# A change to a kernel

A Trainium2 kernel in raw Bass. Each change is traced through the code before it is run; then its result is given, and at the end why.

## The inputs

From the reference program:

~~~python
kernel_name = 'mk_decoder_postln_d2_seqx_r4_eb6af3'
~~~

The reference program's inputs, by name, type and shape:

~~~text
x: float32 [16, 256, 256]
ctx_1024: float32 [16, 256, 256]
mask_1x1xSxS2_ik0: int32 [1, 1, 256, 256]
L0_attn_ln1_g: float32 [256]
L0_attn_ln1_b: float32 [256]
L0_attn_ln2_g: float32 [256]
L0_attn_ln2_b: float32 [256]
L0_attn_tm_k: float32 [256]
L0_attn_tm_v: float32 [256]
L0_attn_tm_r: float32 [256]
L0_attn_time_decay: float32 [256]
L0_attn_time_first: float32 [256]
L0_attn_Wk: float32 [256, 256]
L0_attn_Wv: float32 [256, 256]
L0_attn_Wr: float32 [256, 256]
L0_attn_Wo: float32 [256, 256]
L0_attn_fm_k: float32 [256]
L0_attn_fm_r: float32 [256]
L0_attn_Fk: float32 [1024, 256]
L0_attn_Fr: float32 [256, 256]
L0_attn_Fv: float32 [256, 1024]
L0_xattn_w_q: float32 [256, 256]
L0_xattn_b_q: float32 [256]
L0_xattn_w_k: float32 [256, 256]
L0_xattn_b_k: float32 [256]
L0_xattn_w_v: float32 [256, 256]
L0_xattn_b_v: float32 [256]
L0_xattn_w_o: float32 [256, 256]
L0_xattn_b_o: float32 [256]
L0_ffn_router_w: float32 [7, 256]
L0_ffn_w_gate: float32 [7, 256, 1024]
L0_ffn_w_up: float32 [7, 256, 1024]
L0_ffn_w_down: float32 [7, 1024, 256]
L0_ffn_sw_gate: float32 [1, 256, 1024]
L0_ffn_sw_up: float32 [1, 256, 1024]
L0_ffn_sw_down: float32 [1, 1024, 256]
L1_attn_Wq: float32 [256, 256]
L1_attn_gq: float32 [256]
L1_attn_bq: float32 [256]
L1_attn_Wk: float32 [256, 256]
L1_attn_gk: float32 [256]
L1_attn_bk: float32 [256]
L1_attn_Wv: float32 [256, 256]
L1_attn_gv: float32 [256]
L1_attn_bv: float32 [256]
L1_attn_Wp: float32 [256, 256]
L1_attn_bp: float32 [256]
L1_xattn_Wq: float32 [256, 256]
L1_xattn_bq: float32 [256]
L1_xattn_Wk: float32 [256, 256]
L1_xattn_bk: float32 [256]
L1_xattn_Wv: float32 [256, 256]
L1_xattn_bv: float32 [256]
L1_xattn_Wo: float32 [256, 256]
L1_xattn_bo: float32 [256]
L1_ffn_gate_w: bfloat16 [32, 256]
L1_ffn_bias: float32 [32]
L1_ffn_W1: bfloat16 [32, 256, 128]
L1_ffn_W3: bfloat16 [32, 256, 128]
L1_ffn_W2: bfloat16 [32, 128, 256]
L1_ffn_sw1: bfloat16 [128, 256]
L1_ffn_sw3: bfloat16 [128, 256]
L1_ffn_sw2: bfloat16 [256, 128]
~~~

## The kernel

This version passes the check below. Parts that the changes do not touch are left out, as marked.

~~~python
from contextlib import ExitStack
import numpy as np
import concourse.bass as bass
from concourse import mybir
F32 = mybir.dt.float32
BF16 = mybir.dt.bfloat16
F32R = mybir.dt.float32r
I32 = mybir.dt.int32
U32 = mybir.dt.uint32
ALU = mybir.AluOpType
ACT = mybir.ActivationFunctionType
AX = mybir.AxisListType
P = 128
B, S, D = 16, 256, 256
N = B * S
KC = D // P
TB = S // P
U = 2
STEPS = B // U
NBLK = N // P
HEADS, DH = 16, 16
HPC = P // DH
QUADS = HEADS // 4
F = 1024
FC = F // P
E0, K0 = 7, 2
E0P = 8
# ... lines 28 to 37 stand in the diff
NEG = -1e30
EXP_MAX = 80.0
SCALE = 1.0 / DH ** 0.5
FAR = float(1 << 17)
DVE_STEPS = [25, 41]
# ... lines 43 to 48 left out
class Steps:
    def __init__(self, eng, sem, i, per):
        self.eng, self.sem, self.base, self.n, self.per = eng, sem, i * per, 0, per
    def mark(self, ins):
        self.n += 1
        ins.then_inc(self.sem, 1)
        return self.n
    def after(self, n):
        self.eng.wait_ge(self.sem, self.base + n)
    def do(self, ins):
        self.after(self.mark(ins))
    def close(self):
        assert self.n == self.per, (self.n, self.per)
class Store:
    def __init__(self):
        self.stage_sems = []
    def semaphore(self, nc, name):
        self.stage_sems.append(nc.alloc_semaphore(name=name))
        return self.stage_sems[-1]
# ... lines 68 to 76 left out
def seq(u, i):
    return U * i + u
# ... lines 79 to 83 left out
def setup_stage(nc, st, d):
    with ExitStack() as ctx:
        selrow = ctx.enter_context(nc.sbuf_tensor("setup_selrow", [P, HEADS, P], F32))
        loaded = st.semaphore(nc, "consts_loaded")
        zeroed = st.semaphore(nc, "consts_zeroed")
        shaped = st.semaphore(nc, "consts_shaped")
        padded = st.semaphore(nc, "slots_zeroed")
        decay = st.semaphore(nc, "decay_ready")
        block = ctx.enter_context(nc.Block())
        @block.sync
        def _(sp):
            sp.dma_start(st.vecs[:], d["vecs"]).then_inc(loaded, 16)
# ... lines 96 to 111 stand in the diff
            pool.memset(st.ident[:], 0.0).then_inc(zeroed, 1)
            pool.memset(st.lower[:], 1.0).then_inc(zeroed, 1)
            pool.memset(st.ones[:], 1.0).then_inc(zeroed, 1)
            pool.memset(st.hmask[:], 1.0).then_inc(zeroed, 1)
            pool.memset(selrow[:], 1.0).then_inc(zeroed, 1)
            pool.memset(st.eps[:], EPS).then_inc(zeroed, 1)
            pool.memset(st.blk[:], SCALE).then_inc(zeroed, 1)
            pool.memset(st.neghalf[:], -0.5).then_inc(zeroed, 1)
            pool.iota(st.iota[:], pattern=[[1, E1]], base=0, channel_multiplier=0,
                      allow_small_or_imprecise_dtypes=True).then_inc(zeroed, 1)
            pool.iota(st.base1[:], pattern=[[CAP1, E1]], base=0, channel_multiplier=0,
# ... lines 123 to 135 left out
            blk = st.blk[:].rearrange("p (h r) -> p h r", r=DH)
            pool.affine_select(out=blk, in_=blk, compare_op=ALU.is_ge, fill=0.0, base=0,
                               pattern=[[-DH, HPC], [0, DH]], channel_multiplier=1).then_inc(shaped, 1)
            pool.wait_ge(shaped, 6)
            pool.affine_select(out=blk, in_=blk, compare_op=ALU.is_ge, fill=0.0, base=DH - 1,
# ... lines 141 to 146 left out
        @block.scalar
        def _(act):
            act.wait_ge(loaded, 32)
            n = 2 * VECS.index("L0_attn_time_decay")
            act.activation(st.w[:], st.vecs[:, n:n + KC], ACT.Exp).then_inc(decay, 1)
        @block.vector
        def _(dve):
            dve.memset(st.macc0[:], 0.0).then_inc(decay, 1)
            dve.memset(st.macc1[:], 0.0).then_inc(decay, 1)
            dve.wait_ge(decay, 3)
            dve.wait_ge(zeroed, 11)
            dve.tensor_scalar(st.w[:], st.w[:], -1.0, None, ALU.mult).then_inc(decay, 1)
            dve.wait_ge(decay, 4)
def pool_rstd(pool, st, var, rstd, u, var_ready, rstd_ready, eps_added, count):
    pool.wait_ge(var_ready, count)
    pool.tensor_tensor(rstd[:, u, :], var[:, u, :, 1], st.eps[:, 0:TB], ALU.add).then_inc(eps_added, 1)
    pool.wait_ge(eps_added, count)
    pool.tensor_tensor(rstd[:, u, :], rstd[:, u, :], st.neghalf[:, 0:TB], ALU.pow).then_inc(rstd_ready, 1)
def dve_stats(dve, st, steps, x, stats, var, u, var_ready):
# ... lines 166 to 168 left out
    dve.sem_inc(st.dve_passed, 1)
    dve.bn_aggr(var[:, u, 0, :], stats[:, u, 0, :])
    dve.bn_aggr(var[:, u, 1, :], stats[:, u, 1, :]).then_inc(var_ready, 1)
# ... lines 172 to 176 left out
def rwkv_stage(nc, st, d):
    with ExitStack() as ctx:
        def sb(name, shape, dt=F32):
            return ctx.enter_context(nc.sbuf_tensor("rw_" + name, shape, dt))
        def sem(name):
            return st.semaphore(nc, "rw_" + name)
# ... lines 183 to 204 left out
        stats = [sb(f"stats{n}", [P, U, TB, 6]) for n in range(3)]
        var = [sb(f"var{n}", [P, U, TB, 2]) for n in range(3)]
        rstd = [sb(f"rstd{n}", [P, U, TB]) for n in range(3)]
# ... lines 208 to 211 left out
        x_loaded = [sem(f"x_loaded{u}") for u in range(U)]
        var_ready = [sem(f"var{n}_ready") for n in range(3)]
        rstd_ready = [sem(f"rstd{n}_ready") for n in range(3)]
        eps_added = [sem(f"eps{n}_added") for n in range(3)]
# ... lines 216 to 226 left out
        block = ctx.enter_context(nc.Block())
# ... lines 228 to 241 left out
        def _(sp):
            for u in range(U):
                sp.dma_start(x[:, u], xv[:, TB * u:TB * u + TB, :]).then_inc(x_loaded[u], 16)
            for t, n in ((wk, "L0_attn_Wk"), (wv, "L0_attn_Wv"), (wr, "L0_attn_Wr"), (wo, "L0_attn_Wo"),
                         (fk, "L0_attn_Fk"), (fr, "L0_attn_Fr"), (fv, "L0_attn_Fv")):
                sp.dma_start(t[:], col(d[n])).then_inc(w_loaded, 16)
            with sp.Fori(0, STEPS - 1) as i:
                for u in range(U):
                    sp.wait_ge(x_free, seq(u, i) + 1)
                    sp.dma_start(x[:, u], xv[:, bass.ds(TB * seq(u, i + 1), TB), :]).then_inc(x_loaded[u], 16)
        @block.gpsimd
        def _(pool):
            def rstd_of(u, i, n):
                pool_rstd(pool, st, var[n], rstd[n], u, var_ready[n], rstd_ready[n], eps_added[n], seq(u, i) + 1)
            def half(p, d, a, n):
                on(d, rstd_of, 1)
                on(n, rstd_of, 0)
                on(d, rstd_of, 2)
            all_halves(pool, half)
        @block.tensor
        def _(pe):
# ... lines 263 to 325 left out
        def _(act):
# ... lines 327 to 364 left out
        def _(dve):
# ... lines 366 to 372 left out
            def stats1(u, i, s):
                dve.wait_ge(x_loaded[u], 16 * i + 16)
                dve_stats(dve, st, s, x[:, u], stats[0], var[0], u, var_ready[0])
            def normal1(u, i):
                dve.wait_ge(rstd_ready[0], seq(u, i) + 1)
                dve_normalize(dve, nrm[:, u], x[:, u], var[0], rstd[0], u).then_inc(norm1, 1)
# ... lines 379 to 442 left out
            def normal2(u, i):
                dve.wait_ge(rstd_ready[1], seq(u, i) + 1)
                dve_normalize(dve, nrm[:, u], x2[:, u], var[1], rstd[1], u).then_inc(norm2, 1)
            def channel_blend(u, i, s):
# ... lines 447 to 449 left out
                dve.sem_inc(x_free, 1)
            def add_channel(u, i, s):
# ... lines 452 to 454 left out
                dve.sem_inc(kv_taken, 1)
# ... lines 456 to 458 left out
            def normal3(u, i):
                dve.wait_ge(rstd_ready[2], seq(u, i) + 1)
# ... lines 461 to 476 left out
            dve.sem_inc(kv_taken, 1)
            all_halves(dve, half)
            dve.wait_ge(x1_ready, B)
def xattn_stage(nc, st, d, layer):
# ... lines 481 to 488 left out
    with ExitStack() as ctx:
        def sb(name, shape, dt=F32):
            return ctx.enter_context(nc.sbuf_tensor(pre + name, shape, dt))
        def sem(name):
            return st.semaphore(nc, pre + name)
# ... lines 494 to 513 left out
        xn = sb("xn", [P, TB, D])
        stats = sb("stats", [P, U, TB, 6])
        var = sb("var", [P, U, TB, 2])
        rstd = sb("rstd", [P, U, TB])
# ... lines 518 to 530 left out
        dst = sb("dst", [P, U, TB, topk], U32)
        if masked:
            count, tiles, first = sb("count", [P, E0P]), sb("tiles", [P, E0P]), sb("first", [P, E0P])
# ... lines 534 to 538 left out
        ps = ctx.enter_context(nc.psum_tensor(pre + "ps", [P, U, 4, 512], F32))
# ... lines 540 to 555 left out
        varr, rstdr, epsr, xn_ready = sem("var_ready"), sem("rstd_ready"), sem("eps_added"), sem("xn_ready")
        rt_ready, rT_ready, lg_ready = sem("rt_ready"), sem("rT_ready"), sem("lg_ready")
        earg_ready, e_ready = sem("earg_ready"), sem("e_ready")
        hit_ready, pos_ready, dst_ready = sem("hit_ready"), sem("pos_ready"), sem("dst_ready")
        kept, xn_free = sem("kept"), sem("xn_free")
        sent = sem("rows_sent")
        stored = sem("rows_stored")
        a_steps, d_steps = sem("dve_query_steps"), sem("dve_output_steps")
# ... lines 564 to 570 stand in the diff
        def quad(q, u, j):
            return q[:, u, j // 2, 4 * (j % 2):4 * (j % 2) + 4]
        def all_halves(eng, half):
            half((0, 0), None, (1, 0))
            with eng.Fori(0, STEPS - 1) as i:
                half((1, i), (0, i), (0, i + 1))
                half((0, i + 1), (1, i), (1, i + 1))
            half((1, STEPS - 1), (0, STEPS - 1), None)
            half(None, (1, STEPS - 1), None)
        @block.sync
        def _(sp):
            for u in range(U):
                sp.dma_start(cx[:, u], ctx_v[:, :, S * u:S * u + S]).then_inc(cx_loaded[u], 16)
            for t, n in ((wq, wq_n), (wk, wk_n), (wv, wv_n), (wo, wo_n)):
                sp.dma_start(t[:], col(d[n])).then_inc(w_loaded, 16)
            sp.dma_start(rows[:], d["rows"][first_row:first_row + 2, :].partition_broadcast(P)).then_inc(w_loaded, 16)
            if masked:
                sp.dma_start(mi[:, 0], d["mask"].rearrange("(t p) k -> p t k", p=P)).then_inc(mask_loaded, 16)
                sp.dma_start(mi[:, 1], d["mask_t"].rearrange("(t p) k -> p t k", p=P)).then_inc(mask_loaded, 16)
                sp.wait_ge(preset, 3)
                sp.dma_start(wg[:, :, 0:experts], col(d["L0_ffn_router_w"])).then_inc(w_loaded, 16)
            else:
                sp.dma_start(wg_bf[:], col(d["L1_ffn_gate_w"])).then_inc(w_loaded, 16)
            def load(u, i):
                sp.wait_ge(qkv_ready, seq(u, i - 1) + 1)
                sp.dma_start(cx[:, u], ctx_v[:, :, bass.ds(S * seq(u, i), S)]).then_inc(cx_loaded[u], 16)
            def store(u, i):
                sp.wait_ge(xn_ready, seq(u, i) + 1)
                sp.dma_start(shared_v[:, bass.ds(TB * seq(u, i), TB), :], xn[:]).then_inc(stored, 16)
            with sp.Fori(1, STEPS) as i:
                for u in range(U):
                    load(u, i)
                    if not masked:
                        store(u, i - 1)
            if not masked:
                for u in range(U):
                    store(u, STEPS - 1)
        @block.gpsimd
        def _(pool):
            def rows_in(u, i):
                pool.tensor_copy(xin[:, u], st.res[:, bass.ds(TB * seq(u, i), TB), :]).then_inc(xin_ready, 1)
# ... lines 612 to 618 left out
            def normalized(u, i):
                pool.wait_ge(xn_ready, seq(u, i) + 1)
                pool.sem_inc(st.pool_passed, 1)
            def rows_out(u, i):
                here = bass.ds(TB * seq(u, i), TB)
                pool.tensor_copy(st.res[:, here, :], xn[:]).then_inc(kept, 1)
            def slots_out(u, i):
                here = bass.ds(TB * seq(u, i), TB)
                pool.wait_ge(dst_ready, seq(u, i) + 2)
                pool.sem_inc(st.pool_passed, 1)
# ... lines 629 to 632 left out
                else:
                    pool.tensor_copy(st.slot1[:, here, :], dst[:, u]).then_inc(kept, 1)
# ... lines 635 to 641 left out
            def slots_sent(u, i):
                if not masked:
                    pool.wait_ge(sent, 16 * TB * topk * (seq(u, i) + 1))
                    pool.wait_ge(stored, 16 * (seq(u, i) + 1))
                pool.wait_ge(kept, (4 if masked else 3) * (seq(u, i) + 1))
                pool.sem_inc(xn_free, 1)
            pool.sem_inc(xn_free, 1)
# ... lines 649 to 662 left out
        def _(pe):
# ... lines 664 to 751 left out
            def turn_rows(u, i):
                pe.wait_ge(xn_ready, seq(u, i) + 1)
                turn(bank(u, 2), xn).then_inc(rt_ready, 1)
# ... lines 755 to 810 left out
        def _(act):
# ... lines 812 to 876 left out
        def _(dve):
# ... lines 878 to 894 left out
            dve.sem_inc(dst_ready, 1)
# ... lines 896 to 901 left out
            def masked_queries(u, i):
# ... lines 903 to 911 left out
                dve.sem_inc(ql_ready, 1)
# ... lines 913 to 934 left out
            def normalize(u, i):
                dve.wait_ge(rstdr, seq(u, i) + 1)
                dve.wait_ge(xn_free, seq(u, i) + 1)
                dve_normalize(dve, xn, y[:, u], var, rstd, u).then_inc(xn_ready, 1)
            def choose(u, i, s):
# ... lines 940 to 950 left out
                dve.sem_inc(st.dve_passed, 1)
# ... lines 952 to 954 left out
                dve.sem_inc(st.dve_passed, 1)
# ... lines 956 to 1070 left out
def moe0_stage(nc, st, d):
    with ExitStack() as ctx:
        def sb(name, shape, dt=F32):
            return ctx.enter_context(nc.sbuf_tensor("m0_" + name, shape, dt))
        def sem(name):
            return st.semaphore(nc, "m0_" + name)
# ... lines 1077 to 1079 left out
        idx = sb("idx", [P, TB, K0], U32)
# ... lines 1081 to 1090 left out
        hi_ready, w_ready = sem("w_hi_ready"), sem("w_ready")
        padded, idx_ready, scattered = sem("slots_padded"), sem("idx_ready"), sem("rows_scattered")
        x_ready, t_ready, xh_ready, xl_ready = sem("x_ready"), sem("t_ready"), sem("xh_ready"), sem("xl_ready")
        gu_ready, silu_ready, h_ready = sem("gu_ready"), sem("silu_ready"), sem("h_ready")
        down_done, y_taken, y_stored = sem("down_done"), sem("y_taken"), sem("y_stored")
        steps = sem("dve_steps")
        block = ctx.enter_context(nc.Block())
# ... lines 1098 to 1116 left out
        def _(sp):
            def pad(row):
                sp.dma_start(rows(st.xs0, row), st.zero[:].unsqueeze(1).to_broadcast([P, TB, D])).then_inc(padded, 16)
            def pad_behind(e):
                pad(sp.value_load(st.end0[0:1, e:e + 1], min_val=0, max_val=TILES0_MAX * S))
            total = all_tiles(sp)
            for e in range(0, E0, 2):
                pad_behind(e)
            sp.wait_ge(padded, 16 * len(range(0, E0, 2)))
            for e in range(1, E0, 2):
                pad_behind(e)
            pad(total * S)
            sp.sem_inc(y_stored, 1)
            sp.wait_ge(t_ready, TILES_SHARED)
            sp.wait_ge(scattered, 16 * TB * K0 * TILES_SHARED)
            sp.dma_start(x[:], rows(st.xs0, 0)).then_inc(x_ready, 16)
            with sp.Fori(0, total) as j:
                sp.wait_ge(t_ready, TILES_SHARED + j + 1)
                sp.dma_start(x[:], rows(st.xs0, (j + 1) * S)).then_inc(x_ready, 16)
                sp.wait_ge(y_taken, TILES_SHARED + j + 2)
                sp.dma_start(rows(st.ys0, j * S), y[:]).then_inc(y_stored, 16)
            sp.wait_ge(y_stored, 16 * total + 1)
            sp.sem_inc(st.sp_passed, 1)
        @block.gpsimd
        def _(pool):
            def split(e, b, free):
                pool.wait_ge(down_done, free)
                pool.wait_ge(raw_loaded, 16 * 3 * (e + 1))
                pool.sem_inc(st.pool_passed, 1)
# ... lines 1146 to 1151 left out
            def split_lo(e, b, n):
                pool.wait_ge(hi_ready, 3 * e + n + 1)
                pool.tensor_tensor(w_lo[:, b, n], raw[:, n], w_hi[:, b, n].bitcast(F32), ALU.subtract).then_inc(w_ready, 1)
            def send(t):
                pool.tensor_copy(x[:], st.res[:, bass.ds(TB * t, TB), :]).then_inc(x_ready, 16)
                pool.tensor_copy(idx[:], st.slot0[:, bass.ds(TB * t, TB), :]).then_inc(idx_ready, 1)
                pool.wait_ge(idx_ready, t + 1)
                pool.wait_ge(x_ready, 16 * (t + 1))
                if isinstance(t, int) and t == 0:
                    pool.wait_ge(padded, 16 * (E0 + 1))
                pool.sem_inc(st.pool_passed, 1)
                for n in range(TB):
                    for j in range(K0):
                        pool.indirect_dma_start(
                            out=st.xs0, out_offset=bass.IndirectOffsetOnAxis(ap=idx[:, n, j:j + 1], axis=0),
                            in_=x[:, n, :], in_offset=None).then_inc(scattered, 16)
                pool.wait_ge(scattered, 16 * TB * K0 * (t + 1))
            def send_next(t):
                pool.wait_ge(t_ready, t)
                pool.sem_inc(st.pool_passed, 1)
# ... lines 1172 to 1189 left out
        def _(pe):
# ... lines 1191 to 1227 left out
            def expert(e, b, more):
                first, count = tiles_of(pe, e)
                pe.wait_ge(w_ready, 3 * (e + 1))
                pe.sem_inc(st.pe_passed, 1)
# ... lines 1232 to 1235 left out
        def _(act):
            load_raw(act, 0, shared_loaded)
            for n in range(3):
                act.wait_ge(shared_loaded[n], 16)
                act.activation(w_hi[:, 0, n], raw[:, n], ACT.Copy).then_inc(first_hi, 1)
            def part(t):
                act.wait_ge(t_ready, t + 1)
                act.activation(x_hi[:], xp[:], ACT.Copy).then_inc(xh_ready, 1)
            def tile(t):
                for m in range(FC):
                    act.wait_ge(gu_ready, FC * t + m + 1)
                    act.activation(sg[:, m % 4, :], gu[:, m % 4, 0, :], ACT.Silu).then_inc(silu_ready, 1)
                part(t + 1)
            part(0)
            act.wait_ge(first_lo, 3)
            load_raw(act, 1, 3 * [raw_loaded])
            with act.Fori(0, TILES_SHARED) as t:
                tile(t)
            def expert(e, b, more):
                first, count = tiles_of(act, e)
                if more:
                    act.wait_ge(w_ready, 3 * (e + 1))
                    act.sem_inc(st.act_passed, 1)
                    load_raw(act, e + 2, 3 * [raw_loaded])
                with act.Fori(0, count) as k:
                    tile(TILES_SHARED + first + k)
            over_experts(act, expert)
        @block.vector
        def _(dve):
            dve.sem_inc(y_taken, 1)
# ... lines 1266 to 1286 left out
            def expert(e, b, more):
                first, count = tiles_of(dve, e)
                with dve.Fori(0, count) as k:
                    hidden(TILES_SHARED + first + k)
                    dve.wait_ge(y_stored, 16 * (first + k) + 1)
                    dve.tensor_copy(y[:], yp[:, :, 0:D]).then_inc(y_taken, 1)
            over_experts(dve, expert)
def attn1_stage(nc, st, d):
    with ExitStack() as ctx:
        def sb(name, shape, dt=F32):
            return ctx.enter_context(nc.sbuf_tensor("a1_" + name, shape, dt))
        def sem(name):
            return st.semaphore(nc, "a1_" + name)
# ... lines 1300 to 1304 left out
        yr = sb("yr", [P, U, TB, K0, D])
        idx = sb("idx", [P, U, TB, K0], U32)
        xn = sb("xn", [P, U, TB, D])
# ... lines 1308 to 1316 left out
        stats = sb("stats", [P, U, TB, 6])
        var = sb("var", [P, U, TB, 2])
        rstd = sb("rstd", [P, U, TB])
# ... lines 1320 to 1323 left out
        yr_loaded = [sem(f"yr_loaded{u}") for u in range(U)]
        idx_ready, summed = sem("idx_ready"), sem("summed")
        varr, rstdr, epsr, xn_ready = sem("var_ready"), sem("rstd_ready"), sem("eps_added"), sem("xn_ready")
# ... lines 1327 to 1333 left out
        steps, steps2 = sem("dve_steps"), sem("dve_steps2")
        block = ctx.enter_context(nc.Block())
        @block.sync
        def _(sp):
            sp.dma_start(rows[:], d["rows"][len(ROWS) - 1:, :].partition_broadcast(P)).then_inc(w_loaded, 16)
            for t, n in zip(w + [wp], ("L1_attn_Wq", "L1_attn_Wk", "L1_attn_Wv", "L1_attn_Wp")):
                sp.dma_start(t[:], col(d[n])).then_inc(w_loaded, 16)
        @block.gpsimd
        def _(pool):
            def gather(i, u, start):
                pool.tensor_copy(idx[:, u], st.slot0[:, bass.ds(TB * U * i + TB * u, TB), :]).then_inc(idx_ready, 1)
                pool.wait_ge(idx_ready, start)
                pool.sem_inc(st.pool_passed, 1)
                for t in range(TB):
                    for j in range(K0):
                        pool.indirect_dma_start(
                            out=yr[:, u, t, j, :], out_offset=None, in_=st.ys0,
                            in_offset=bass.IndirectOffsetOnAxis(ap=idx[:, u, t, j:j + 1], axis=0)).then_inc(yr_loaded[u], 16)
            for u in range(U):
                gather(0, u, u + 1)
            with pool.Fori(0, STEPS - 1) as i:
                for u in range(U):
                    pool_rstd(pool, st, var, rstd, u, varr, rstdr, epsr, U * i + u + 1)
                for u in range(U):
                    pool.wait_ge(summed, U * i + u + 1)
                    pool.sem_inc(st.pool_passed, 1)
# ... lines 1360 to 1370 left out
        def _(pe):
# ... lines 1372 to 1377 left out
            with pe.Fori(0, STEPS) as i:
                for u in range(U):
                    pe.wait_ge(xn_ready, U * i + u + 1)
                    turn(bank(u, 0), xn[:, u]).then_inc(t_ready, 1)
# ... lines 1382 to 1390 left out
            pe.wait_ge(kept, B + 1)
# ... lines 1392 to 1419 left out
        def _(act):
            act.sem_inc(kept, 1)
            with act.Fori(0, STEPS) as i:
# ... lines 1423 to 1425 left out
                for u in range(U):
                    act.wait_ge(proj_ready, U * i + u + 1)
                    act.sem_inc(st.act_passed, 1)
# ... lines 1429 to 1432 left out
            act.wait_ge(kept, B + 1)
# ... lines 1434 to 1447 left out
        def _(dve):
            with dve.Fori(0, STEPS) as i:
                s = Steps(dve, steps, i, U * 7)
                for u in range(U):
                    blk = TB * U * i + TB * u
                    dve.wait_ge(yr_loaded[u], 16 * TB * K0 * (i + 1))
# ... lines 1454 to 1460 left out
                    dve.sem_inc(summed, 1)
                    dve_stats(dve, st, s, acc[:, u], stats, var, u, varr)
                for u in range(U):
                    dve.wait_ge(rstdr, U * i + u + 1)
                    s.mark(dve_normalize(dve, xn[:, u], acc[:, u], var, rstd, u))
                    s.after(s.n)
                    dve.sem_inc(st.dve_passed, 1)
                    dve.tensor_copy(st.res[:, bass.ds(TB * U * i + TB * u, TB), :], xn[:, u]).then_inc(xn_ready, 1)
                for u in range(U):
                    dve.wait_ge(kept, U * i + u + 2)
                    dve.sem_inc(st.dve_passed, 1)
# ... lines 1472 to 1476 left out
            dve.wait_ge(counted, B)
# ... lines 1478 to 1492 left out
            dve.sem_inc(out_ready, 1)
            with dve.Fori(0, STEPS) as i:
                s = Steps(dve, steps2, i, U * 4)
# ... lines 1496 to 1500 left out
                for u in range(U):
                    s.mark(dve.tensor_tensor(xn[:, u], st.res[:, bass.ds(TB * U * i + TB * u, TB), :],
                                             rows[:].to_broadcast([P, TB, D]), ALU.add))
                for u in range(U):
                    dve.wait_ge(vv_ready, U * i + u + 1)
                    dve.tensor_tensor(vvb[:, u], bank(u, 1)[:, :, 0:P],
                                      st.blk[:].unsqueeze(1).to_broadcast([P, KC, P]), ALU.mult).then_inc(vvb_ready, 1)
                for u in range(U):
                    dve.wait_ge(y_ready, U * i + u + 1)
                    s.after(s.n)
                    s.do(dve.tensor_tensor(xn[:, u], xn[:, u], bank(u, 3), ALU.add))
                    dve_stats(dve, st, s, xn[:, u], stats, var, u, var2)
                for u in range(U):
                    dve.wait_ge(rstd2, U * i + u + 1)
                    dve_normalize(dve, st.res[:, bass.ds(TB * U * i + TB * u, TB), :], xn[:, u], var, rstd,
# ... lines 1516 to 1522 stand in the diff
        def sem(name):
            return st.semaphore(nc, "m1_" + name)
        w1_all = sb("w1_all", [P, E1 + 1, KC, I1], BF16)
        w3_all = sb("w3_all", [P, E1 + 1, KC, I1], BF16)
        w2_all = sb("w2_all", [P, E1 + 1, D], BF16)
# ... lines 1528 to 1535 left out
        ps = ctx.enter_context(nc.psum_tensor("m1_ps", [P, U, 4, 512], F32))
        def bank(u, n):
            return ps[:, u, n, :].rearrange("p (a b) -> p a b", a=2)
        first_loaded, pair_loaded = sem("first_loaded"), sem("pair_loaded")
        w_ready, w2_ready = sem("w_ready"), sem("w2_ready")
        x_loaded, y_stored = [sem(f"x_loaded{u}") for u in range(U)], [sem(f"y_stored{u}") for u in range(U)]
# ... lines 1542 to 1548 stand in the diff
        def tile_rows(dram, t):
            return dram[bass.ds(S * t, S), :].rearrange("(n p) c -> p n c", p=P)
        @block.sync
        def _(sp):
            w1v = d["L1_ffn_W1"].rearrange("e (k p) n -> p e k n", p=P)
            w3v = d["L1_ffn_W3"].rearrange("e (k p) n -> p e k n", p=P)
            w2v = d["L1_ffn_W2"].rearrange("e p n -> p e n")
            def load_weights(e, n, loaded):
                for k in range(KC):
                    sp.dma_start(w1_all[:, bass.ds(e, n), k, :], w1v[:, bass.ds(e, n), k, :]).then_inc(loaded, 16)
                    sp.dma_start(w3_all[:, bass.ds(e, n), k, :], w3v[:, bass.ds(e, n), k, :]).then_inc(loaded, 16)
                sp.dma_start(w2_all[:, bass.ds(e, n), :], w2v[:, bass.ds(e, n), :]).then_inc(loaded, 16)
            def load_pair(i):
                sp.wait_ge(pair_loaded, 16 * LOADS * (i - EARLY) + 1)
                load_weights(U * i, U, pair_loaded)
            for u in range(U):
                sp.dma_start(x[:, u], tile_rows(st.xs1, u)).then_inc(x_loaded[u], 16)
                sp.sem_inc(y_stored[u], 1)
# ... lines 1567 to 1594 stand in the diff
                pool.tensor_copy(w1[:, u], w1_all[:, bass.ds(e, 1)].squeeze(1)).then_inc(w_ready, 1)
                pool.tensor_copy(w3[:, u], w3_all[:, bass.ds(e, 1)].squeeze(1)).then_inc(w_ready, 1)
            def used(i, u):
                pool.wait_ge(gu_ready, seq(u, i - 1) + 1)
                pool.sem_inc(st.pool_passed, 1)
            pool.wait_ge(first_loaded, 2 * 16 * LOADS)
            for u in range(U):
                widen(u, u)
            with pool.Fori(1, EARLY) as i:
                for u in range(U):
                    used(i, u)
                    widen(seq(u, i), u)
            with pool.Fori(EARLY, routed_pairs) as i:
                pool.wait_ge(pair_loaded, 16 * LOADS * (i - EARLY + 1) + 1)
# ... lines 1609 to 1618 stand in the diff
                pe.wait_ge(x_loaded[u], 16 * (i + 1))
                for t in range(TB):
                    for c in range(KC):
                        ins = pe.transpose(bank(u, 0)[:, c, t * P:t * P + P], x[:, u, t, c * P:c * P + P], st.ident[:])
                ins.then_inc(t_ready, 1)
            def gate_up(i, u):
                pe.wait_ge(xl_ready, seq(u, i) + 1)
                pe.wait_ge(w_ready, 2 * (seq(u, i) + 1))
# ... lines 1627 to 1644 left out
            with pe.Fori(0, pairs - 1) as i:
# ... lines 1646 to 1651 left out
            gate_up(pairs - 1, 1)
            for u in range(U):
                down(pairs - 1, u)
        @block.scalar
        def _(act):
            act.sem_inc(y_ready, U)
# ... lines 1658 to 1663 left out
            def output(i, u):
                act.wait_ge(down_done, seq(u, i) + 1)
                act.wait_ge(y_stored[u], 16 * i + 1)
                act.activation(y[:, u], bank(u, 2), ACT.Copy).then_inc(y_ready, 1)
            def widen_down(e, u):
                act.activation(w2[:, u], w2_all[:, bass.ds(e, 1)].squeeze(1), ACT.Copy).then_inc(w2_ready, 1)
# ... lines 1670 to 1684 left out
            with act.Fori(0, EARLY - 1) as i:
                step_pair(i, (seq(0, i + 1), seq(1, i + 1)))
            with act.Fori(EARLY - 1, routed_pairs - 1) as i:
                act.wait_ge(pair_loaded, 16 * LOADS * (i - EARLY + 2) + 1)
                step_pair(i, (seq(0, i + 1), seq(1, i + 1)))
            with act.Fori(routed_pairs - 1, pairs - 1) as i:
                step_pair(i, (E1, E1))
# ... lines 1692 to 1697 stand in the diff
                dve.wait_ge(xh_ready, seq(u, i) + 1)
                dve.tensor_tensor(x_lo[:, u], bank(u, 0), x_hi[:, u].bitcast(F32), ALU.subtract).then_inc(xl_ready, 1)
            def hidden(i, u):
                s = Steps(dve, steps, seq(u, i), 2)
                dve.wait_ge(silu_ready, seq(u, i) + 1)
                s.do(dve.tensor_tensor(h[:, u, :], sg[:, u, :], bank(u, 1)[:, 1, :], ALU.mult))
                s.do(dve.tensor_copy(h_hi[:, u, :], h[:, u, :]))
                dve.tensor_tensor(h_lo[:, u, :], h[:, u, :], h_hi[:, u, :].bitcast(F32), ALU.subtract).then_inc(h_ready, 1)
                s.close()
            for u in range(U):
                low(0, u)
            hidden(0, 0)
            with dve.Fori(0, pairs - 1) as i:
                low(i + 1, 0)
                hidden(i, 1)
# ... lines 1713 to 1784 stand in the diff
                    for j in range(K1):
                        for t in range(TB):
                            n_sum = s.mark(dve.scalar_tensor_tensor(sh[:, u, t, :], yr[:, u, t, j, :],
                                                                    st.gate1[:, bass.ds(blk + t, 1), j:j + 1].squeeze(1),
                                                                    sh[:, u, t, :], ALU.mult, ALU.add))
# ... lines 1790 to 1796 stand in the diff
def xattn0_stage(nc, st, d):
# ... lines 1798 to 1804 stand in the diff
        def sb(name, shape, dt=F32):
            return ctx.enter_context(nc.sbuf_tensor(name, shape, dt))
        def dram(name, shape):
            return nc.dram_tensor(name, shape, F32, kind="Internal").ap()
        st.res = sb("res", [P, NBLK, D])
        st.vecs = sb("vecs", [P, KC * len(VECS)])
        st.ebias = sb("ebias", [P, E1])
        st.zero = sb("zero", [P, D])
        st.ident = sb("ident", [P, P])
        st.identb = sb("identb", [P, P], BF16)
        st.lower = sb("lower", [P, P], BF16)
        st.ones = sb("ones", [P, P], BF16)
        st.hmask = sb("hmask", [P, HPC])
        st.selrow = sb("selrow", [P, HEADS, P], F32R)
        st.eps = sb("eps", [P, 8])
        st.dve_passed = ctx.enter_context(nc.semaphore("dve_passed"))
        st.act_passed = ctx.enter_context(nc.semaphore("act_passed"))
        st.sp_passed = ctx.enter_context(nc.semaphore("sp_passed"))
        st.pe_passed = ctx.enter_context(nc.semaphore("pe_passed"))
        st.pool_passed = ctx.enter_context(nc.semaphore("pool_passed"))
        st.consts_ready = ctx.enter_context(nc.semaphore("consts_ready"))
        st.blk = sb("blk", [P, P])
        st.neghalf = sb("neghalf", [P, 8])
        st.iota = sb("iota", [P, E1])
        st.base1 = sb("base1", [P, E1])
        st.w = sb("w", [P, KC])
        st.macc0 = sb("macc0", [P, U, E0P], BF16)
        st.macc1 = sb("macc1", [P, U, E1], BF16)
        st.slot0 = sb("slot0", [P, NBLK, K0], U32)
        st.gate0 = sb("gate0", [P, NBLK, K0])
        st.slot1 = sb("slot1", [P, NBLK, K1], U32)
        st.gate1 = sb("gate1", [P, NBLK, K1])
        st.expert0 = sb("expert0", [P, NBLK, K0])
        st.rank0 = sb("rank0", [P, NBLK, K0])
        st.tile0 = sb("tile0", [P, E0P], I32)
# ... lines 1840 to 1850 stand in the diff
      "L1_xattn_Wq", "L1_xattn_Wk", "L1_xattn_Wv", "L1_ffn_gate_w", "L0_xattn_w_o", "L1_xattn_Wo"]
def kernel(**inputs):
    import numpy as _np
    import concourse.bacc as _bacc
    from concourse import mybir as _mybir
# ... lines 1856 to 1858 left out
    arrays["x"] = a["x"].reshape(N, D)
    arrays["ctx"] = _np.ascontiguousarray(a["ctx_1024"].reshape(N, D).T)
# ... lines 1861 to 1872 left out
    d = {n: nc.dram_tensor("in_" + n, v.shape, _mybir.dt.from_np(v.dtype), kind="ExternalInput").ap()
         for n, v in arrays.items()}
    out = nc.dram_tensor("out", (N, D), F32, kind="ExternalOutput").ap()
    decoder(nc, d, out)
    r = _run(nc, [{"in_" + n: v for n, v in arrays.items()}], core_ids=[0])
    return r.results[0]["out"].reshape(B, S, D)
~~~

## The check

Each version is built for the chip and then run in the instruction-level simulator with its race detector on. The run must end, and the outputs must be finite and agree with the reference within bounds. A version can fail by a data race, a semaphore race, a deadlock, NaN or inf, wrong values, a read of memory that it has not written, or a refusal by the build. The simulator fills memory that was never written with NaN and refuses most reads of bytes that still belong to an earlier tile.

## Change 1, to the kernel above

~~~diff
--- before.py
+++ after.py
@@ -28,10 +28,9 @@
 TILES_SHARED = N // S
 E1, K1, I1 = 32, 4, 128
 CAP1 = 2 * (2 * 512) * K1 // E1
-SHARED1 = E1 * CAP1
-DUMP1 = SHARED1 + N
-ROWS1 = DUMP1 + S
-TILES1 = (SHARED1 + N) // S
+SLOTS1 = E1 * CAP1
+DUMP1 = SLOTS1
+TILES1 = (SLOTS1 + N) // S
 TILES0_MIN = N * K0 // S
 TILES0_MAX = TILES0_MIN + E0
 EPS = 1e-5
@@ -96,16 +95,16 @@
             sp.dma_start(st.ebias[:], d["L1_ffn_bias"].partition_broadcast(P)).then_inc(loaded, 16)
             sp.wait_ge(loaded, 32)
             sp.wait_ge(zeroed, 1)
-            for r in range(0, SHARED1, 8 * P):
-                n = min(8 * P, SHARED1 - r)
+            for r in range(0, SLOTS1, 8 * P):
+                n = min(8 * P, SLOTS1 - r)
                 sp.dma_start(st.xs1[r:r + n, :].rearrange("(n p) c -> p n c", p=P),
                              st.zero[:].unsqueeze(1).to_broadcast([P, n // P, D])).then_inc(padded, 16)
-            sp.dma_start(st.ys1[DUMP1:ROWS1, :].rearrange("(n p) c -> p n c", p=P),
+            sp.dma_start(st.ys1[DUMP1:DUMP1 + S, :].rearrange("(n p) c -> p n c", p=P),
                          st.zero[:].unsqueeze(1).to_broadcast([P, TB, D])).then_inc(padded, 16)
             first, n = TILES0_MIN * S, E0 * TB
             sp.dma_start(st.ys0[first:first + E0 * S, :].rearrange("(n p) c -> p n c", p=P),
                          st.zero[:].unsqueeze(1).to_broadcast([P, n, D])).then_inc(padded, 16)
-            sp.wait_ge(padded, 16 * (-(-SHARED1 // (8 * P)) + 2))
+            sp.wait_ge(padded, 16 * (-(-SLOTS1 // (8 * P)) + 2))
         @block.gpsimd
         def _(pool):
             pool.memset(st.zero[:], 0.0).then_inc(zeroed, 1)
@@ -564,7 +563,7 @@
         counted, tiles_ready = sem("counted"), sem("tiles_ready")
         block = ctx.enter_context(nc.Block())
         ctx_v = d["ctx"].rearrange("(k p) n -> p k n", p=P)
-        shared_v = st.xs1[SHARED1:SHARED1 + N, :].rearrange("(n p) c -> p n c", p=P)
+        shared_v = st.xsh.rearrange("(n p) c -> p n c", p=P)
         GROUPS = QUADS * TB
         def group(u, t):
             return ps[:, u, 2 * t:2 * t + 2].rearrange("p k (a b) -> p (k a) b", a=2)
@@ -1516,7 +1515,8 @@
                                   u).then_inc(out_ready, 1)
                 s.close()
             dve.wait_ge(out_ready, B + 1)
-def moe1_stage(nc, st, d):
+def moe1_stage(nc, st, d, out):
+    W, ROUNDS = 4, B // 4
     with ExitStack() as ctx:
         def sb(name, shape, dt=F32):
             return ctx.enter_context(nc.sbuf_tensor("m1_" + name, shape, dt))
@@ -1542,7 +1542,20 @@
         t_ready, xh_ready, xl_ready, gu_ready = sem("t_ready"), sem("xh_ready"), sem("xl_ready"), sem("gu_ready")
         silu_ready, h_ready, down_done, y_ready = sem("silu_ready"), sem("h_ready"), sem("down_done"), sem("y_ready")
         steps = sem("dve_steps")
+        sh = sb("sh", [P, W, TB, D])
+        yr = sb("yr", [P, W, TB, K1, D])
+        idx = sb("idx", [P, W, TB, K1], U32)
+        xn = sb("xn", [P, W, TB, D])
+        stats = sb("stats", [P, W, TB, 6])
+        var = sb("var", [P, W, TB, 2])
+        rstd = sb("rstd", [P, W, TB])
+        sh_loaded, yr_loaded = [sem(f"sh_loaded{u}") for u in range(W)], [sem(f"yr_loaded{u}") for u in range(W)]
+        stored = [sem(f"stored{u}") for u in range(W)]
+        idx_ready, summed, out_steps = sem("idx_ready"), sem("summed"), sem("dve_out_steps")
+        varr, rstdr, epsr, xn_ready = sem("var_ready"), sem("rstd_ready"), sem("eps_added"), sem("xn_ready")
         block = ctx.enter_context(nc.Block())
+        sh_v = st.ysh.rearrange("(n p) c -> p n c", p=P)
+        out_v = out.rearrange("(n p) c -> p n c", p=P)
         pairs, routed_pairs = TILES1 // U, E1 // U
         EARLY = 4
         LOADS = 2 * KC + 1
@@ -1567,28 +1580,50 @@
             load_weights(0, U * EARLY, first_loaded)
             load_weights(E1, 1, first_loaded)
             sp.sem_inc(pair_loaded, 1)
-            def load(i, u):
+            def load(i, u, tile):
                 sp.wait_ge(t_ready, seq(u, i - 1) + 1)
-                sp.dma_start(x[:, u], tile_rows(st.xs1, seq(u, i))).then_inc(x_loaded[u], 16)
-            def store(i, u):
+                sp.dma_start(x[:, u], tile).then_inc(x_loaded[u], 16)
+            def load_routed(i, u):
+                load(i, u, tile_rows(st.xs1, seq(u, i)))
+            def load_shared(i, u):
+                load(i, u, tile_rows(st.xsh, seq(u, i - routed_pairs)))
+            def store(i, u, tile):
                 sp.wait_ge(y_ready, seq(u, i) + U + 1)
-                sp.dma_start(tile_rows(st.ys1, seq(u, i)), y[:, u]).then_inc(y_stored[u], 16)
+                sp.dma_start(tile, y[:, u]).then_inc(y_stored[u], 16)
+            def store_routed(i, u):
+                store(i, u, tile_rows(st.ys1, seq(u, i)))
+            def store_shared(i, u):
+                store(i, u, tile_rows(st.ysh, seq(u, i - routed_pairs)))
             for u in range(U):
-                load(1, u)
+                load_routed(1, u)
             with sp.Fori(0, routed_pairs - EARLY) as i:
                 load_pair(i + EARLY)
                 for u in range(U):
-                    load(i + 2, u)
-                    store(i, u)
-            with sp.Fori(routed_pairs - EARLY, pairs - 2) as i:
-                for u in range(U):
-                    load(i + 2, u)
-                    store(i, u)
+                    load_routed(i + 2, u)
+                    store_routed(i, u)
+            with sp.Fori(routed_pairs - EARLY, routed_pairs - 2) as i:
+                for u in range(U):
+                    load_routed(i + 2, u)
+                    store_routed(i, u)
+            with sp.Fori(routed_pairs - 2, routed_pairs) as i:
+                for u in range(U):
+                    load_shared(i + 2, u)
+                    store_routed(i, u)
+            with sp.Fori(routed_pairs, pairs - 2) as i:
+                for u in range(U):
+                    load_shared(i + 2, u)
+                    store_shared(i, u)
             for i in (pairs - 2, pairs - 1):
                 for u in range(U):
-                    store(i, u)
+                    store_shared(i, u)
             for u in range(U):
                 sp.wait_ge(y_stored[u], 16 * pairs + 1)
+            for u in range(W):
+                sp.dma_start(sh[:, u], sh_v[:, TB * u:TB * u + TB, :]).then_inc(sh_loaded[u], 16)
+            with sp.Fori(0, ROUNDS - 1) as i:
+                for u in range(W):
+                    sp.wait_ge(xn_ready, W * i + u + 1)
+                    sp.dma_start(sh[:, u], sh_v[:, bass.ds(TB * (W * (i + 1) + u), TB), :]).then_inc(sh_loaded[u], 16)
         @block.gpsimd
         def _(pool):
             def widen(e, u):
@@ -1609,10 +1644,32 @@
                 for u in range(U):
                     used(i, u)
                     widen(seq(u, i), u)
-            with pool.Fori(routed_pairs, pairs) as i:
-                for u in range(U):
-                    used(i, u)
-                    widen(E1, u)
+            for u in range(U):
+                used(routed_pairs, u)
+                widen(E1, u)
+            pool.wait_ge(w_ready, 2 * U * (routed_pairs + 1))
+            pool.sem_inc(w_ready, 2 * U * (pairs - routed_pairs - 1))
+            for u in range(U):
+                pool.wait_ge(y_stored[u], 16 * routed_pairs + 1)
+            def gather(i, u, count):
+                pool.tensor_copy(idx[:, u], st.slot1[:, bass.ds(TB * (W * i + u), TB), :]).then_inc(idx_ready, 1)
+                pool.wait_ge(idx_ready, count)
+                pool.sem_inc(st.pool_passed, 1)
+                for t in range(TB):
+                    for j in range(K1):
+                        pool.indirect_dma_start(
+                            out=yr[:, u, t, j, :], out_offset=None, in_=st.ys1,
+                            in_offset=bass.IndirectOffsetOnAxis(ap=idx[:, u, t, j:j + 1], axis=0)).then_inc(yr_loaded[u], 16)
+            for u in range(W):
+                gather(0, u, u + 1)
+            with pool.Fori(0, ROUNDS - 1) as i:
+                for u in range(W):
+                    pool_rstd(pool, st, var, rstd, u, varr, rstdr, epsr, W * i + u + 1)
+                    pool.wait_ge(summed, W * i + u + 1)
+                    pool.sem_inc(st.pool_passed, 1)
+                    gather(i + 1, u, W * (i + 1) + u + 1)
+            for u in range(W):
+                pool_rstd(pool, st, var, rstd, u, varr, rstdr, epsr, W * (ROUNDS - 1) + u + 1)
         @block.tensor
         def _(pe):
             def turn(i, u):
@@ -1692,6 +1749,14 @@
             gate(pairs - 1, 1)
             for u in range(U):
                 output(pairs - 1, u)
+            for u in range(W):
+                act.sem_inc(stored[u], 1)
+            with act.Fori(0, ROUNDS) as i:
+                for u in range(W):
+                    act.wait_ge(xn_ready, W * i + u + 1)
+                    act.dma_start(out_v[:, bass.ds(TB * (W * i + u), TB), :], xn[:, u]).then_inc(stored[u], 16)
+            for u in range(W):
+                act.wait_ge(stored[u], 16 * ROUNDS + 1)
         @block.vector
         def _(dve):
             def low(i, u):
@@ -1713,72 +1778,10 @@
                 low(i + 1, 1)
                 hidden(i + 1, 0)
             hidden(pairs - 1, 1)
-def output_stage(nc, st, d, out):
-    U, STEPS = 4, B // 4
-    with ExitStack() as ctx:
-        def sb(name, shape, dt=F32):
-            return ctx.enter_context(nc.sbuf_tensor("out_" + name, shape, dt))
-        def sem(name):
-            return st.semaphore(nc, "out_" + name)
-        sh = sb("sh", [P, U, TB, D])
-        yr = sb("yr", [P, U, TB, K1, D])
-        idx = sb("idx", [P, U, TB, K1], U32)
-        xn = sb("xn", [P, U, TB, D])
-        stats = sb("stats", [P, U, TB, 6])
-        var = sb("var", [P, U, TB, 2])
-        rstd = sb("rstd", [P, U, TB])
-        sh_loaded, yr_loaded = [sem(f"sh_loaded{u}") for u in range(U)], [sem(f"yr_loaded{u}") for u in range(U)]
-        stored = [sem(f"stored{u}") for u in range(U)]
-        idx_ready, summed, steps = sem("idx_ready"), sem("summed"), sem("dve_steps")
-        varr, rstdr, epsr, xn_ready = sem("var_ready"), sem("rstd_ready"), sem("eps_added"), sem("xn_ready")
-        block = ctx.enter_context(nc.Block())
-        sh_v = st.ys1[SHARED1:SHARED1 + N, :].rearrange("(n p) c -> p n c", p=P)
-        out_v = out.rearrange("(n p) c -> p n c", p=P)
-        @block.sync
-        def _(sp):
-            for u in range(U):
-                sp.dma_start(sh[:, u], sh_v[:, TB * u:TB * u + TB, :]).then_inc(sh_loaded[u], 16)
-            with sp.Fori(0, STEPS - 1) as i:
-                for u in range(U):
-                    sp.wait_ge(xn_ready, U * i + u + 1)
-                    sp.dma_start(sh[:, u], sh_v[:, bass.ds(TB * U * (i + 1) + TB * u, TB), :]).then_inc(sh_loaded[u], 16)
-        @block.scalar
-        def _(act):
-            for u in range(U):
-                act.sem_inc(stored[u], 1)
-            with act.Fori(0, STEPS) as i:
-                for u in range(U):
-                    act.wait_ge(xn_ready, U * i + u + 1)
-                    act.dma_start(out_v[:, bass.ds(TB * U * i + TB * u, TB), :], xn[:, u]).then_inc(stored[u], 16)
-            for u in range(U):
-                act.wait_ge(stored[u], 16 * STEPS + 1)
-        @block.gpsimd
-        def _(pool):
-            def gather(i, u, count):
-                pool.tensor_copy(idx[:, u], st.slot1[:, bass.ds(TB * U * i + TB * u, TB), :]).then_inc(idx_ready, 1)
-                pool.wait_ge(idx_ready, count)
-                pool.sem_inc(st.pool_passed, 1)
-                for t in range(TB):
-                    for j in range(K1):
-                        pool.indirect_dma_start(
-                            out=yr[:, u, t, j, :], out_offset=None, in_=st.ys1,
-                            in_offset=bass.IndirectOffsetOnAxis(ap=idx[:, u, t, j:j + 1], axis=0)).then_inc(yr_loaded[u], 16)
-            for u in range(U):
-                gather(0, u, u + 1)
-            with pool.Fori(0, STEPS - 1) as i:
-                for u in range(U):
-                    pool_rstd(pool, st, var, rstd, u, varr, rstdr, epsr, U * i + u + 1)
-                    pool.wait_ge(summed, U * i + u + 1)
-                    pool.sem_inc(st.pool_passed, 1)
-                    gather(i + 1, u, U * (i + 1) + u + 1)
-            for u in range(U):
-                pool_rstd(pool, st, var, rstd, u, varr, rstdr, epsr, U * (STEPS - 1) + u + 1)
-        @block.vector
-        def _(dve):
-            with dve.Fori(0, STEPS) as i:
-                s = Steps(dve, steps, i, U * (3 + TB * K1))
-                for u in range(U):
-                    blk = TB * U * i + TB * u
+            with dve.Fori(0, ROUNDS) as i:
+                s = Steps(dve, out_steps, i, W * (3 + TB * K1))
+                for u in range(W):
+                    blk = TB * (W * i + u)
                     dve.wait_ge(sh_loaded[u], 16 * (i + 1))
                     s.do(dve.tensor_tensor(sh[:, u], sh[:, u], st.res[:, bass.ds(blk, TB), :], ALU.add))
                     dve.wait_ge(yr_loaded[u], 16 * TB * K1 * (i + 1))
@@ -1790,7 +1793,7 @@
                         s.after(n_sum)
                     dve.sem_inc(summed, 1)
                     dve_stats(dve, st, s, sh[:, u], stats, var, u, varr)
-                    dve.wait_ge(rstdr, U * i + u + 1)
+                    dve.wait_ge(rstdr, W * i + u + 1)
                     dve.wait_ge(stored[u], 16 * i + 1)
                     dve_normalize(dve, xn[:, u], sh[:, u], var, rstd, u).then_inc(xn_ready, 1)
                 s.close()
@@ -1798,7 +1801,7 @@
     xattn_stage(nc, st, d, 0)
 def xattn1_stage(nc, st, d):
     xattn_stage(nc, st, d, 1)
-STAGES = [setup_stage, rwkv_stage, xattn0_stage, moe0_stage, attn1_stage, xattn1_stage, moe1_stage]
+STAGES = [setup_stage, rwkv_stage, xattn0_stage, moe0_stage, attn1_stage, xattn1_stage]
 def decoder(nc, d, out):
     st = Store()
     with ExitStack() as ctx:
@@ -1840,11 +1843,12 @@
         st.tiles0 = sb("tiles0", [P, E0], I32)
         st.end0 = sb("end0", [P, E0], I32)
         st.xs0, st.ys0 = dram("xs0", [(TILES0_MAX + 1) * S, D]), dram("ys0", [TILES0_MAX * S, D])
-        st.xs1, st.ys1 = dram("xs1", [ROWS1, D]), dram("ys1", [ROWS1, D])
+        st.xs1, st.ys1 = dram("xs1", [SLOTS1, D]), dram("ys1", [SLOTS1 + S, D])
+        st.xsh, st.ysh = dram("xsh", [N, D]), dram("ysh", [N, D])
         for stage in STAGES:
             stage(nc, st, d)
             st.end_stage(nc)
-        output_stage(nc, st, d, out)
+        moe1_stage(nc, st, d, out)
 _T = ["L0_attn_Wk", "L0_attn_Wv", "L0_attn_Wr", "L0_attn_Wo", "L0_attn_Fk", "L0_attn_Fr", "L0_attn_Fv",
       "L0_xattn_w_q", "L0_xattn_w_k", "L0_xattn_w_v", "L0_ffn_router_w",
       "L1_attn_Wq", "L1_attn_Wk", "L1_attn_Wv", "L1_attn_Wp",
~~~

### Trace

1. The diff, hunk by hunk.
 - Constants: `SHARED1`, `ROWS1` go; `SLOTS1 = E1 * CAP1`, `DUMP1 = SLOTS1`.
 - Setup: zero fills of `xs1`, of the `ys1` dump rows, and the `padded` wait.
 - xattn: `shared_v` now views `st.xsh`.
 - moe1: new `out`, `W`, `ROUNDS`, seven SBUF buffers, 19 semaphores, `sh_v`, `out_v`.
 - moe1 SP: loads and stores split into routed and shared; `sh` loads at the end.
 - moe1 Pool: shared widening done once, `sem_inc(w_ready, ...)`, then gathers and rstd.
 - moe1 ACT and DVE: the output loops are appended; `output_stage` is removed.
 - Decoder: DRAM `xs1`, `ys1`, `xsh`, `ysh`; moe1 is called last, with `out`.

2. Numbers. `CAP1` = 2*1024*4/32 = 256 and `SLOTS1` = 8192. `TILES1` = (8192+4096)/256 = 48, so `pairs` = 24, `routed_pairs` = 16, `EARLY` = 4, `W` = 4, `ROUNDS` = 4. The setup fills `xs1` in 8 DMAs, plus two others: 10 increments of 16, and the wait is 16*(8+2) = 160. The `ys1` dump fill covers rows 8192 to 8447, exactly the end of `[SLOTS1 + S, D]`.

3. SP loads by hand. Pairs 0 and 1 are loaded ahead. `Fori(0, 12)` loads 2..13, `Fori(12, 14)` loads 14 and 15, all from `xs1`, last tile 31, rows to 8191. `Fori(14, 16)` calls `load_shared(i + 2, u)` with 16 and 17, shared tiles 0..3. `Fori(16, 22)` loads 18..23, last tile 2*7+1 = 15, rows to 4095 of `xsh`. Nothing is skipped or repeated.

4. SP stores. Pairs 0..11, 12..13 and 14..15 go to `ys1`, tiles 0..31. Pairs 16..21 and then 22, 23 go to `ysh`, tiles 0..15. Every row of both tensors that a later step may read is written: `ys1` 0..8191 by stores, the dump by setup; `ysh` 0..4095.

5. Does `xsh` hold data? `store(u, i)` in xattn1 writes `shared_v[:, bass.ds(TB * seq(u, i), TB), :]` for all 16 sequences, and `pool.wait_ge(stored, 16 * (seq(u, i) + 1))` follows each. The stage boundary precedes moe1. The row layout (n p) matches `tile_rows`. Closed.

6. Does shrinking `xs1` put a scatter out of bounds? There are 4096*4 = 16384 assignments for 8192 slots, so dropped rows must exist. `ys1` keeps dump rows, and `xs1` does not. If the scatter wrote row 8192, it would leave `xs1`. The scatter is in the omitted lines after `pool.tensor_copy(st.slot1[:, here, :], dst[:, u])`, so whether it carries a bound is not visible. Those lines are unchanged, and so name neither `SHARED1` nor `ROWS1`; a bound in terms of `DUMP1` or `E1 * CAP1` would stay consistent. This remains an open risk, with no printed line showing a failure.

7. `w_ready`. Pool widens pairs 0..15 and then pair 16 with `E1`: 17*4 = 68 increments. `pool.wait_ge(w_ready, 2 * U * (routed_pairs + 1))` is 68. Then `sem_inc` adds 2*2*7 = 28, reaching 96. PE needs 2*(seq+1): 66 and 68 for pair 16, 70 for pair 17, 96 at seq 47. Could the bulk increment satisfy a wait before its copy lands? The 68 wait on the same queue precedes it, so all copies are complete. The float copies `w1[:, u]` and `w3[:, u]` are overwritten by nothing after pair 16, so all later shared tiles read `E1` weights.

8. Is overwriting by pair 16 protected? `used(routed_pairs, u)` waits `gu_ready` for seq(u, 15)+1, 31 and 32. Both PE readers have finished by then.

9. Gathers against `ys1` stores. Pool waits `y_stored[u] >= 16*16+1 = 257` for both u. The count starts at 1 and each store adds 16. Could store 16 fill in for store 15's missing engines? The Trainium skill's DMA page warns of exactly that when two DMAs share a semaphore. Store 16 waits `y_ready`, which comes from ACT `output(16, u)` after `act.wait_ge(y_stored[u], 16 * i + 1)`, again 257. Only one store per slot is in flight, so 257 means stores 0..15 have landed. Later stores go to `ysh`, a different tensor from the gather source.

10. Could Pool block the tail? It stalls for 257 after having posted `w_ready` = 96. The store of pair 15 depends on SP, PE, ACT and DVE, none of which needs a further Pool increment. `rstd` is only wanted after DVE enters the output rounds. No cycle.

11. Gather and sum. `gather(0, u, u + 1)` gives `idx_ready` 1..4; round i+1 uses 4*(i+1)+u+1, ending at 16. Each slot receives 8 DMAs, 128 counts, and DVE waits `16 * TB * K1 * (i + 1)`. The next gather into `yr[:, u]` follows `summed >= W*i+u+1`, which DVE posts after `s.after(n_sum)`. The `idx[:, u]` overwrite also follows that wait, hence after the gathers that read it. `pool_passed` is raised before each group of DMAs as in the other gathers.

12. `sh`. SP waits `y_stored[u]` = 16*24+1 = 385 for both slots before the first `sh` load. That is the DMA completion wait needed for a DRAM read after write. Reload for round i+1 waits `xn_ready >= W*i+u+1`, raised when the normalize that reads `sh[:, u]` completes. Loops cover rounds 1..3; `sh_loaded` peaks at 64, as DVE wants.

13. ACT tail. `stored[u]` gets 1, and DVE's round 0 waits 16*0+1. ACT reaches that increment after `output(pairs - 1, u)`, which needs nothing from the output rounds. ACT then waits `xn_ready` 1..16 and stores; DVE reuses `xn[:, u]` only at `16 * i + 1`. The final wait is 65 for all four. The `out` rows `TB * (W * i + u)` run 0..31 blocks.

14. DVE. `out_steps` is distinct from `steps`, which `hidden` uses. Per round the marks are 4*(3+8) = 44, consistent with `Steps(..., W * (3 + TB * K1))` and the removed formula. Pool's last rstd calls use 4*3+u+1 = 13..16, the final `var_ready` values. Pool's new work has no PSUM operands.

15. Space. New buffers per partition: `sh` 8192, `yr` 32768, `xn` 8192, `idx` 128, `stats` 192, `var` 64, `rstd` 32: 49568 bytes. The printed moe1 weights are 3*16896 = 50688. Printed persistent buffers include `res` 32768 and `selrow` 8192, with the others small. The sum of these is about 141 KB plus small ones, against about 208 KiB usable; the omitted working tiles of moe1 (x, y, h and weight slots of 2 to 4 KiB each) would have to exceed 60 KiB to break it. The exact total cannot be formed, but the margin is wide. Semaphores grow by 19 in one stage, small against the 256 on the core, of which some are reserved.

16. Does the removed stage boundary order anything else? `st.res`, `st.slot1` and `st.gate1` come from earlier stages. The printed moe1 accesses do not write them. `ys1` and `ysh` are covered by steps 9 and 12. The last stage had no `end_stage` before, and has none now.

17. Weighing. The riskiest new access is the early gather of `ys1` during the shared tiles, closed by `pool.wait_ge(y_stored[u], 16 * routed_pairs + 1)`. The `w_ready` bulk increment is closed by the 68 wait. What remains is the unseen bound of the `xs1` scatter in step 6. The printed lines show no failure, so the forecast is a pass.

Verdict before the run: it passes the check (chance of passing: 83 in 100).

### Result

The version passed the check.

## Why change 1 passed

A near version failed with a semaphore race:

~~~text
SemaphoreRace: PE (I-10750) waits for semaphore $108 m1_w_ready >= 66, which can be met by Pool (I-10348) (incremented it to 65), Pool (I-10349) (incremented it to 66) and also by Pool (I-10354) (incremented it to 96): on hardware the wait may pass after either.
~~~

From that version to this one:

~~~diff
--- before.py
+++ after.py
@@ -1648,4 +1648,5 @@
                 used(routed_pairs, u)
                 widen(E1, u)
+            pool.wait_ge(w_ready, 2 * U * (routed_pairs + 1))
             pool.sem_inc(w_ready, 2 * U * (pairs - routed_pairs - 1))
             for u in range(U):
~~~

The easiest place to break is the replacement of the per-pair shared widening by one bulk increment. Pool widens pairs 0 to 16, two copies per slot, so `w_ready` reaches 17*4 = 68 by completions. `pool.sem_inc(w_ready, 2 * U * (pairs - routed_pairs - 1))` then adds 2*2*7 = 28, reaching 96, which is what PE needs at its last `pe.wait_ge(w_ready, 2 * (seq(u, i) + 1))`.

The increment is a sequencer instruction. The Trainium skill (PSUM page) states that the sequencer waits only for dispatch of earlier instructions, not for their completion. So it must not be issued while copies of pair 16 may still be running. `pool.wait_ge(w_ready, 2 * U * (routed_pairs + 1))` is a wait for 68, so every copy has finished before the 28 are added.

The near version lacks exactly that line. Its message names PE's wait for 66, the first slot of pair 16. The two copies raise the count to 65 and 66, but the increment that reached 96 could also meet the wait. The message gives the consequence: a wait that can also be met by an increment ordered neither after it nor after the increments it counted may pass after either. PE could then read `w1` or `w3` before they are widened. With the line present, 66 and 68 can be met only by copy completions, and the same weights serve pairs 17 to 23.

The trace in hindsight. The forecast was right. Step 7 decided it: it recounted 68, 28 and 96, asked whether the bulk increment could satisfy a wait before its copy lands, and closed that with the 68 wait. The near version's message confirms this line as the guard. Step 8 rightly covers the overwrite of the slots by pair 16.

Step 6 rested on the left-out scatter and left its bound open; the pass settles it for the inputs run. Step 15 could form no full space total because working tiles are left out; the accepted build settles that it fits. What the chip does is not run.

To carry over. When repeated producer increments are replaced by one bulk `sem_inc` on the same semaphore, check that the bulk increment is ordered after the real completions that each consumer's wait counts, or after that wait; otherwise a consumer's wait can be met by the bulk increment instead of the copy it needs.
